# A change to a kernel

A Trainium2 kernel in raw Bass. Each change is traced through the code before it is run; then its result is given, and at the end why.

## The inputs

From the reference program:

~~~python
kernel_name = 'mk_adj_ffn_d1_adj_r2_87bd6e'
~~~

The reference program's inputs, by name, type and shape:

~~~text
x: float32 [4096, 512]
adj: float32 [4096, 4096]
L0_gnn_W_q: float32 [512, 512]
L0_gnn_b_q: float32 [512]
L0_gnn_W_k: float32 [512, 512]
L0_gnn_b_k: float32 [512]
L0_gnn_W_v: float32 [512, 512]
L0_gnn_b_v: float32 [512]
L0_ffn_routing_token: float32 [512]
L0_ffn_gamma_light: float32 [512]
L0_ffn_w1_light: float32 [512, 256]
L0_ffn_b1_light: float32 [256]
L0_ffn_w2_light: float32 [256, 512]
L0_ffn_b2_light: float32 [512]
L0_ffn_gamma_heavy: float32 [512]
L0_ffn_w1_heavy: float32 [512, 2048]
L0_ffn_b1_heavy: float32 [2048]
L0_ffn_w2_heavy: float32 [2048, 512]
L0_ffn_b2_heavy: float32 [512]
~~~

## The kernel

This version passes the check below. Parts that the changes do not touch are left out, as marked.

~~~python
from contextlib import ExitStack
import numpy as np
import concourse.bass as bass
from concourse import mybir
ALU = mybir.AluOpType
ACT = mybir.ActivationFunctionType
AX_X = mybir.AxisListType.X
F32 = mybir.dt.float32
F16 = mybir.dt.float16
I32 = mybir.dt.int32
U32 = mybir.dt.uint32
P = 128
# ... lines 13 to 32 left out
HALF = NT // 2
# ... lines 34 to 39 left out
TILES = [b for g in MEMBERS for b in g] + [HALF + b for g in reversed(MEMBERS) for b in g]
K_OF = [TILE_K[b % HALF] for b in TILES]
# ... lines 42 to 68 left out
        if K_OF[u] > FIRST:
            chain.step(last)
            chain.step(dve.match_replace(keep["spare"][:, :], top_keys[:, u, 0:FIRST], rk[:, TILES[u], 0:KEYS], 0.0))
            last = dve.max(top_keys[:, u, FIRST:MOST], keep["spare"][:, :])
    chain.step(last)
    chain.step(dve.tensor_scalar(keep["valid"][:, mine, :], top_keys[:, mine, :], 0.0, None, ALU.is_gt))
    return dve.tensor_scalar(keep["idx"][:, mine, :], top_keys[:, mine, :], -1.0, 0.0, ALU.add, ALU.max)
def count_classes(dve, chain, w, h):
    mine = slice(h * HALF, (h + 1) * HALF)
    chain.step(dve.tensor_scalar(w["dcap"][:, :], w["deg"][:, mine], float(CLASSES - 1), None, ALU.min))
    return dve.tensor_tensor(w["hot"][:, :, :], w["dcap"][:, :].unsqueeze(1).broadcast_to([P, CLASSES, HALF]),
                             w["class_f"][:, :].unsqueeze(2).broadcast_to([P, CLASSES, HALF]), ALU.is_equal)
def prefix_classes(pe, keep, ps, h):
    flat = keep["ranking"]["hot"][:, :, :].rearrange("p c i -> p (c i)")
    pe.matmul(ps[:, 0, :], keep["before"][:, :], flat, start=True, stop=True)
    return pe.matmul(ps[:, 1, :], keep["ones16"][:, :], flat, start=True, stop=True)
def rank_tokens(dve, chain, w, ps, h):
    mine = slice(h * HALF, (h + 1) * HALF)
    run, spots, rank_f, rank_i = w["run"], w["spots"], w["rank_f"], w["rank_i"]
    chain.step(dve.tensor_tensor_scan(run[:, 1:], w["ones256"][:, :], ps[:, 1, :], 0.0, ALU.mult, ALU.add))
    chain.step(dve.tensor_tensor(spots[:, :], run[:, 0:2 * P], ps[:, 0, :], ALU.add))
    chain.step(dve.tensor_tensor(spots[:, :], spots[:, :], w["hot"][:, :, :].rearrange("p c i -> p (c i)"), ALU.mult))
    chain.step(dve.tensor_reduce(rank_f[:, mine], spots[:, :].rearrange("p (c i) -> p i c", c=CLASSES), AX_X, ALU.add))
    chain.step(dve.tensor_copy(rank_i[:, mine], rank_f[:, mine]))
    dve.tensor_scalar(w["row_f"][:, :], rank_f[:, mine], float(HALF), float(h * HALF * P), ALU.mult, ALU.add)
    chain.step(dve.tensor_single_scalar(w["rank_tile"][:, :], rank_i[:, mine], 7, ALU.logical_shift_right))
    chain.step(dve.tensor_tensor(w["beyond"][:, h], run[:, HALF:HALF * CLASSES:HALF], w["caps"][:, :], ALU.is_gt))
    return dve.scalar_tensor_tensor(rank_i[:, mine], w["rank_tile"][:, :], float(1 - HALF * P), w["row_f"][:, :], ALU.mult, ALU.add)
def scatter_record(pool, w, ranktab, t):
    return pool.indirect_dma_start(out=ranktab, out_offset=bass.IndirectOffsetOnAxis(ap=w["rank_i"][:, t:t + 1], axis=0),
                                   in_=w["rec"][:, t, :], in_offset=None)
def gnn_ffn_kernel(nc, x, adj, wq, bq, wk, bk, wv_t, bv, rtok, gl, w1l, b1l, w2l, b2l,
                   gh, w1h, b1h, w2h, b2h, out):
    qytab = nc.dram_tensor("qytab", (N, 2 * D), F32).ap()
    qtab, ytab = qytab[:, 0:D], qytab[:, D:2 * D]
    qcopy = nc.dram_tensor("qcopy", (N, D), F32).ap()
    ranktab = nc.dram_tensor("ranktab", (N, REC), F32).ap()
    nattab = nc.dram_tensor("nattab", (N, 2), F32).ap()
    x1tab = nc.dram_tensor("x1tab", (N, D), F32).ap()
    y2ttab = nc.dram_tensor("y2ttab", (NT, P, KC * 2 * P), F16).ap()
    with ExitStack() as ctx:
        def sb(name, shape, dt, c=ctx):
            return c.enter_context(nc.sbuf_tensor(name, shape, dt))
        keep = {
            "wv": sb("wv", [P, KC, 2, D], F16), "bvw": sb("bvw", [P, D], F16), "b2w": sb("b2w", [P, D], F16), "ym": sb("ym", [32, D], F16),
            "ident": sb("ident", [P, P], F32), "ident16": sb("ident16", [P, P], F16),
            "zeros": sb("zeros", [P, D], F16), "ones16": sb("ones16", [P, P], F16), "c64": sb("c64", [P, P], F16),
            "ones": sb("ones_f", [P, P], F32), "before": sb("before", [P, P], F16),
            "shares": sb("shares", [P, NT, 2], F32), "tok": sb("tok", [P, NT], I32), "cs": sb("cs", [P, NT], F32),
            "overflow": sb("overflow", [P, 1], I32), "token_no": sb("token_no", [P, NT], I32),
            "w1l": sb("w1l_hl", [P, 2, KC, HL], F16), "w2l": sb("w2l_hl", [P, 2, HL // P, D], F16),
            "b1l": sb("b1l_sb", [P, HL // P], F32), "b1h": sb("b1h_sb", [P, HH // P], F32),
            "gain_h": sb("gain_h", [P, KC], F32),
        }
        keep["s"] = keep["shares"][:, :, 0]
        sem = Semaphores(nc)
        with ExitStack() as listing:
            def rows(name, shape, dt):
                return sb(name, shape, dt, listing)
            lists = {
                **keep,
                "rk": rows("rk", [P, NT, REC], F32), "top_keys": rows("top_keys", [P, NT, MOST], F32), "spare": rows("spare", [P, KEYS], F32),
                "idx": rows("idx", [P, NT, MOST], I32), "valid": rows("valid", [P, NT, MOST], F32),
                "ranking": {
                    "rec": rows("rec", [P, NT, REC], F32), "deg": rows("deg", [P, NT], F32), "listed": rows("listed", [P, NG], F32),
                    "class_f": rows("class_f", [P, CLASSES], F32), "caps": rows("caps", [P, CLASSES - 1], F32),
                    "dcap": rows("dcap", [P, HALF], F32), "hot": rows("hot", [P, CLASSES, HALF], F16),
                    "run": rows("run", [P, 2 * P + 1], F32), "spots": rows("spots", [P, 2 * P], F32), "ones256": rows("ones256", [P, 2 * P], F32),
                    "rank_f": rows("rank_f", [P, NT], F32), "rank_i": rows("rank_i", [P, NT], I32),
                    "row_f": rows("row_f", [P, HALF], F32), "rank_tile": rows("rank_tile", [P, HALF], I32),
                    "beyond": rows("beyond", [P, 2, CLASSES - 1], F32), "facts": rows("over_facts", [P, 4], F32), "over": rows("over", [P, 2], F32),
                },
            }
            scan_and_project(nc, lists, x, adj, wq, bq, wk, bk, wv_t, bv, gl, w1l, w2l, gh, b1l, b2l, b1h,
                             ytab, qtab, ranktab, sem)
            sem.done()
            attend_listed(nc, lists, rtok, qytab, ranktab, nattab, x1tab, y2ttab, sem)
        sem.done()
        overflow = nc.values_load(keep["overflow"][0:1, 0:1], min_val=0, max_val=P)
        with nc.If(overflow > 0):
# ... lines 149 to 160 stand in the diff
def scan_and_project(nc, keep, x, adj, wq, bq, wk, bk, wv_t, bv, gl, w1l, w2l, gh, b1l, b2l, b1h,
                     ytab, qtab, ranktab, sem):
    with ExitStack() as ctx:
        def sb(name, shape, dt):
            return ctx.enter_context(nc.sbuf_tensor(name, shape, dt))
        def pb(name, shape, dt):
            return ctx.enter_context(nc.psum_tensor(name, shape, dt))
        def sems(*names):
            return [sem(n) for n in names]
        adj_sb = sb("adj_sb", [P, ADJ, SEGS, SEG + FIRST], F32)
        xg = sb("xg", [P, 2, GROUP, D], F32)
        wq_sb, wk_sb = (sb(n, [P, KC, D], F32) for n in ("wq_sb", "wk_sb"))
        wv_sb, w1l_raw, w2l_raw = wq_sb, wk_sb[:, 0:2, :].rearrange("p a (b n) -> p (a b) n", n=HL), wk_sb[:, 2:4, :]
        bq_sb, bk_sb, gl_sb, gh_sb, gain_l, u32 = (sb(n, [P, KC], F32) for n in ("bq_sb", "bk_sb", "gl_sb", "gh_sb", "gain_l", "u32"))
        bq_wide = sb("bq_wide", [P, KC, P], F32)
        bv_sb, b2_sb, half_row = sb("bv_sb", [P, D], F32), sb("b2_sb", [P, D], F32), sb("half_row", [P, 3, D], F16)
        m32 = sb("m32", [P, 2, D], F32)
        m_hl, u_hl = sb("m_hl", [P, KC, 2, D], F16), sb("u_hl", [P, KC, 2], F16)
        wrow, c_ms = sb("wrow", [P, D], F16), sb("c_ms", [P, P], F16)
        c0 = sb("c0", [P, 1], F32)
        w = keep["ranking"]
        rec, deg, listed = w["rec"], w["deg"], w["listed"]
        ones8, half_pow = sb("ones8", [P, FIRST], F32), sb("half_pow", [P, 1], F32)
        jbase_i, jbase = sb("jbase_i", [P, KEYS], I32), sb("jbase", [P, KEYS], F32)
        class_i, third = sb("class_i", [P, CLASSES], I32), sb("third", [P, 1], F32)
        part_i, hi_mask, lo_mask = sb("part_i", [P, 1], I32), sb("hi_mask", [P, 1], F32), sb("lo_mask", [P, 1], F32)
        stats, mv = sb("stats", [P, 2, GROUP, 6], F32), sb("mv", [P, 2, GROUP, 2], F32)
        var_eps, rstd = sb("var_eps", [P, 2, GROUP], F32), sb("rstd", [P, 2, GROUP], F32)
        y32 = sb("y32", [P, 4, D], F32)
        y_rows = sb("y_rows", [P, 3, 2, D], F16)
        y_t = sb("y_t", [P, 3, 2, KC, P], F16)
        q32 = sb("q32", [P, 4, D], F32)
        c_part = sb("c_part", [P, 2, GROUP], F32)
        counted_junk = sb("counted_junk", [P, N], F16)
        raw = sb("raw", [P, 2, GROUP, KEYS], U32)
        spot = sb("spot", [P, GROUP, KEYS], F32)
        ym_hi, ym_lo, ym_part = (sb(n, [32, D], F16) for n in ("ym_hi", "ym_lo", "ym_part"))
        ps_q = [pb(f"ps_q{i}", [P, D], F32) for i in range(2)]
        ps_t = [pb(f"ps_t{i}", [P, 2 * KC, P], F16) for i in range(2)]
        ps_v = pb("ps_v", [P, 16 + 2 * GROUP], F32)
        ps_c = [pb("ps_c", [P, GROUP, 2], F32), ps_v[:, 16:].rearrange("p (s e) -> p s e", s=GROUP)]
        ps_y = pb("ps_y", [P, D], F32)
        ps_r = pb("ps_r", [P, 2, 2 * P], F32)
        qk_in, bqk_in, gains_in, bv_in, wv_in, light_in, biases_in = sems(
            "qk_in", "bqk_in", "gains_in", "bv_in", "wv_in", "light_in", "biases_in")
        x_in, adj_in = [sem("x_in0"), sem("x_in1")], [sem(f"adj_in{r}") for r in range(ADJ)]
        y_out, q_out = [sem(f"y_out{r}") for r in range(4)], [sem(f"q_out{r}") for r in range(4)]
        rank_out, rk_in = sem("rank_out0"), sem("rk_in0")
        pool0, consts, dve0, act0 = sems("pool0", "consts", "dve0", "act0")
        bq_ready, m_done, m_copied, m_ready, vec_done, w_done, w_high, rows_ready, u_ready = sems(
            "bq_ready", "m_done", "m_copied", "m_ready", "vec_done", "w_done", "w_high", "rows_ready", "u_ready")
        split_high, split_low = sems("split_high", "split_low")
        scanned, entries_counted, keyed = sems("scanned", "entries_counted", "keyed")
        var_ready, rstd_ready, y_ready, rows_high, rows_low, rows_used = sems(
            "var_ready", "rstd_ready", "y_ready", "rows_high", "rows_low", "rows_used")
        t_full, t_left, q_full, q_left, c_full, c_read = sems("t_full", "t_left", "q_full", "q_left", "c_full", "c_read")
        class_ready, prefixed, ranked = sems("class_ready", "prefixed", "ranked")
        summed, mean_high, noted, mean_rows, idx_ready, prep = sems("summed", "mean_high", "noted", "mean_rows", "idx_ready0", "prep0")
        x_groups = x.rearrange("(g s p) d -> g p s d", s=GROUP, p=P)
        adj_tiles = adj.rearrange("(t p) (r j) -> t p r j", p=P, r=SEGS)
        rank_halves = ranktab.rearrange("(h p b) n -> h p (b n)", h=2, p=P)
        y_tiles, q_tiles = ytab.rearrange("(t p) d -> t p d", p=P), qtab.rearrange("(t p) d -> t p d", p=P)
        with nc.Block() as block:
            @block.sync
            def _(sp):
                def load_x(g):
                    wait(sp, y_ready, GROUP * (g - 1))
                    sp.dma_start(xg[:, g % 2], x_groups[g]).then_inc(x_in[g % 2], 16)
                def load_adj(t):
                    wait(sp, scanned, t - ADJ + 1)
                    wait(sp, entries_counted, t - ADJ + 1)
                    sp.dma_start(adj_sb[:, t % ADJ, :, 0:SEG], adj_tiles[t]).then_inc(adj_in[t % ADJ], 16)
                def store_y(t):
                    sp.wait_ge(y_ready, t + 1)
                    sp.dma_start(y_tiles[t], y32[:, t % 4]).then_inc(y_out[t % 4], 16)
                def store_q(t):
                    sp.wait_ge(q_left, t + 1)
                    sp.dma_start(q_tiles[t], q32[:, t % 4]).then_inc(q_out[t % 4], 16)
                sp.dma_start(wk_sb[:, :, :], wk.rearrange("(c p) k -> p c k", p=P)).then_inc(qk_in, 16)
                sp.dma_start(wq_sb[:, :, :], wq.rearrange("(c p) k -> p c k", p=P)).then_inc(qk_in, 16)
# ... lines 241 to 253 left out
                for step in range(STEPS):
# ... lines 255 to 264 left out
                            sp.dma_start(t[:, :], s.rearrange("(c p) -> p c", p=P),
                                         allow_slow_non_contiguous=True).then_inc(biases_in, 16)
                    for t in x_at(step):
                        store_y(t)
                        if t % GROUP == GROUP - 1 and t // GROUP + 2 < NG:
                            load_x(t // GROUP + 2)
                    for t in x_at(step - 3):
                        store_q(t)
                    if step == RECORDS0_STEP:
                        sp.wait_ge(rank_out, 16 * HALF)
                        sp.dma_start(keep["rk"][:, 0:HALF, :].rearrange("p b n -> p (b n)"), rank_halves[0]).then_inc(rk_in, 16)
                for t in x_at(STEPS - 3) + x_at(STEPS - 2) + x_at(STEPS - 1):
                    store_q(t)
                sp.wait_ge(biases_in, 32)
                for r in range(4):
                    sp.wait_ge(y_out[r], 16 * NT // 4)
                    sp.wait_ge(q_out[r], 16 * NT // 4)
            @block.gpsimd
            def _(pool):
                ch = Chain(pool, pool0)
                pool.memset(adj_sb[:, :, :, SEG:SEG + FIRST], 1.0).then_inc(consts, 1)
                pool.memset(ones8[:, :], 1.0).then_inc(consts, 1)
                ch.step(pool.memset(keep["ident"][:, :], 0.0))
                ch.step(pool.affine_select(out=keep["ident"][:, :], in_=keep["ident"][:, :], compare_op=ALU.not_equal,
                                           fill=1.0, base=0, pattern=[[-1, P]], channel_multiplier=1))
                pool.tensor_copy(keep["ident16"][:, :], keep["ident"][:, :])
                pool.memset(keep["ones16"][:, :], 1.0)
                pool.memset(keep["c64"][:, :], YS)
                pool.memset(c_ms[:, :], MS)
                pool.memset(wrow[:, :], 0.0)
                pool.memset(keep["bvw"][:, :], 0.0)
                pool.memset(keep["b2w"][:, :], 0.0)
                pool.memset(half_pow[:, :], -0.5)
                pool.memset(keep["zeros"][:, :], 0.0).then_inc(consts, 1)
                pool.memset(keep["ones"][:, :], 1.0)
                pool.memset(w["ones256"][:, :], 1.0)
                pool.iota(jbase_i[:, :], pattern=[[2 * SEG, SEGS], [0, FIRST]], base=2, channel_multiplier=0)
                pool.iota(class_i[:, :], pattern=[[-1, CLASSES]], base=CLASSES - 1, channel_multiplier=0)
                pool.iota(part_i[:, :], pattern=[[0, 1]], base=0, channel_multiplier=1)
                pool.iota(keep["token_no"][:, :], pattern=[[P, NT]], base=0, channel_multiplier=1)
                for c in range(CLASSES - 1):
                    pool.memset(w["caps"][:, c:c + 1], float(room(CLASSES - 1 - c)))
                ch.step(pool.memset(keep["before"][:, :], 1.0))
                pool.affine_select(out=keep["before"][:, :], in_=keep["before"][:, :], compare_op=ALU.is_gt, fill=0.0, base=0,
                                   pattern=[[1, P]], channel_multiplier=-1).then_inc(consts, 1)
                def powers(g):
                    pool.wait_ge(var_ready, g + 1)
                    pool.tensor_tensor(rstd[:, g % 2], var_eps[:, g % 2], half_pow[:, :].broadcast_to([P, GROUP]),
                                       ALU.pow).then_inc(rstd_ready, 1)
                def normalise(t):
                    g, s = t // GROUP, t % GROUP
                    if s == 0:
                        powers(g)
                        pool.wait_ge(rstd_ready, g + 1)
                    wait(pool, y_out[t % 4], 16 * (t // 4))
                    wait(pool, rows_high, t - 3)
                    wait(pool, rows_low, t - 3)
                    pool.tensor_scalar(y32[:, t % 4], xg[:, g % 2, s], mv[:, g % 2, s, 0:1], rstd[:, g % 2, s:s + 1],
                                       ALU.subtract, ALU.mult).then_inc(y_ready, 1)
                def low_rows(t):
                    pool.wait_ge(rows_high, t + 1)
                    pool.tensor_tensor(y_rows[:, t % 3, 1, :], y32[:, t % 4], y_rows[:, t % 3, 0, :],
                                       ALU.subtract).then_inc(rows_low, 1)
                def low_wv():
                    pool.wait_ge(split_high, 1)
                    pool.tensor_tensor(keep["wv"][:, :, 1, :], wv_sb[:, :, :], keep["wv"][:, :, 0, :], ALU.subtract).then_inc(split_low, 1)
                def low_light():
                    pool.wait_ge(split_high, 2)
                    pool.tensor_tensor(keep["w1l"][:, 1], w1l_raw[:, :, :], keep["w1l"][:, 0], ALU.subtract).then_inc(split_low, 1)
                    pool.wait_ge(split_high, 3)
                    pool.tensor_tensor(keep["w2l"][:, 1], w2l_raw[:, :, :], keep["w2l"][:, 0], ALU.subtract).then_inc(split_low, 1)
                def scatter(t):
                    if t == 0:
                        pool.wait_ge(ranked, 1)
                        pool.wait_ge(keyed, HALF // GROUP)
                        pool.wait_ge(c_read, HALF // GROUP)
                        pool.wait_ge(noted, 1)
                    scatter_record(pool, w, ranktab, t).then_inc(rank_out, 16)
                normalise(0)
                for t in range(NT):
                    if t + 1 < NT:
                        normalise(t + 1)
                    low_rows(t)
                    if t == 10:
# ... lines 349 to 358 stand in the diff
                ch = Chain(dve, dve0)
                def statistics(g):
                    dve.wait_ge(x_in[g % 2], 16 * (g // 2 + 1))
                    wait(dve, y_ready, GROUP * (g - 1))
                    for s in range(GROUP):
                        last = dve.bn_stats(stats[:, g % 2, s], xg[:, g % 2, s])
                    ch.step(last)
                    for s in range(GROUP):
                        last = dve.bn_aggr(mv[:, g % 2, s], stats[:, g % 2, s])
                    ch.step(last)
                    dve.tensor_scalar(var_eps[:, g % 2], mv[:, g % 2, :, 1], EPS_LN, 1.0 / (YS * YS), ALU.add,
                                      ALU.mult).then_inc(var_ready, 1)
                def undo(g):
                    mine = slice(g * GROUP, (g + 1) * GROUP)
                    dve.wait_ge(rstd_ready, g + 1)
                    dve.tensor_copy(rec[:, mine, MEAN], mv[:, g % 2, :, 0])
                    dve.reciprocal(rec[:, mine, SIGMA], rstd[:, g % 2])
                def scan(t):
                    dve.wait_ge(adj_in[t % ADJ], 16 * (t // ADJ + 1))
                    for r in range(SEGS):
                        last = dve.max_index(raw[:, t // GROUP % 2, t % GROUP, r * FIRST:(r + 1) * FIRST], ones8[:, :],
                                             adj_sb[:, t % ADJ, r, :])
                    last.then_inc(scanned, 1)
                def keys(g):
                    dve.wait_ge(scanned, GROUP * (g + 1))
                    ch.step(dve.scalar_tensor_tensor(spot[:, :, :], raw[:, g % 2], 2.0, jbase[:, :].unsqueeze(1).broadcast_to([P, GROUP, KEYS]),
                                                     ALU.mult, ALU.add))
                    mine = rec[:, g * GROUP:(g + 1) * GROUP, 0:KEYS]
                    dve.scalar_tensor_tensor(mine, raw[:, g % 2], float(SEG), spot[:, :, :], ALU.is_lt, ALU.mult).then_inc(keyed, 1)
                    dve.wait_ge(keyed, g + 1)
                    ch.step(dve.tensor_scalar(spot[:, :, :], mine, 0.0, None, ALU.is_gt, ALU.add, accum_out=listed[:, g:g + 1]))
                def low_m(kc):
                    dve.wait_ge(m_copied, 2 * kc + 2)
                    dve.tensor_tensor(m_hl[:, kc, 1, :], m32[:, kc % 2, :], m_hl[:, kc, 0, :], ALU.subtract).then_inc(m_ready, 1)
                def vectors():
                    dve.wait_ge(vec_done, 1)
                    dve.tensor_scalar(c0[:, :], ps_v[:, 8:9], ZS, None, ALU.mult)
                    ch.step(dve.tensor_scalar(u32[:, :], ps_v[:, 0:4], MS, None, ALU.mult))
                    ch.step(dve.tensor_copy(u_hl[:, :, 0], u32[:, :]))
                    dve.tensor_tensor(u_hl[:, :, 1], u32[:, :], u_hl[:, :, 0], ALU.subtract).then_inc(u_ready, 1)
                    dve.wait_ge(w_high, 2)
                    dve.scalar_tensor_tensor(wrow[32:33, :], ps_r[32:33, :, :].rearrange("p a b -> p (a b)"), YS, half_row[32:33, 0, :],
                                             ALU.mult, ALU.subtract).then_inc(rows_ready, 1)
                def shift(g):
                    dve.wait_ge(c_full, g + 1)
                    ch.step(dve.tensor_scalar(c_part[:, g % 2], ps_c[g % 2][:, :, 0], ZS / (YS * MS), c0[:, 0:1], ALU.mult, ALU.add))
                    dve.scalar_tensor_tensor(rec[:, g * GROUP:(g + 1) * GROUP, SHIFT], ps_c[g % 2][:, :, 1], ZS / (YS * MS),
                                             c_part[:, g % 2], ALU.mult, ALU.add).then_inc(c_read, 1)
                dve.wait_ge(consts, 4)
                dve.tensor_copy(jbase[:, :], jbase_i[:, :])
                dve.tensor_copy(w["class_f"][:, :], class_i[:, :])
                dve.tensor_copy(rec[:, :, TOKEN], keep["token_no"][:, :]).then_inc(noted, 1)
                dve.tensor_copy(keep["shares"][:, :, 1], keep["token_no"][:, :])
                dve.tensor_scalar(hi_mask[:, :], part_i[:, :], 0.0, None, ALU.is_equal)
                dve.tensor_scalar(lo_mask[:, :], part_i[:, :], 1.0, None, ALU.is_equal)
                dve.memset(w["run"][:, 0:1], 0.0)
                dve.memset(keep["top_keys"][:, :, :], 0.0)
                ch.step(dve.tensor_scalar(third[:, :], part_i[:, :], 2.0, None, ALU.is_equal))
                ch.step(dve.tensor_tensor(hi_mask[:, :], hi_mask[:, :], third[:, :], ALU.add))
                for step in range(STEPS):
                    if step < NT:
                        scan(step)
                    if step == 0:
                        dve.wait_ge(bqk_in, 32)
                        dve.tensor_copy(bq_wide[:, :, :], bq_sb[:, :].unsqueeze(2).broadcast_to([P, KC, P])).then_inc(bq_ready, 1)
                        statistics(0)
                        low_m(0)
                        low_m(1)
                    if step == 1:
                        low_m(2)
                        low_m(3)
                    if step == 2:
                        vectors()
                    if step == 3:
                        dve.wait_ge(gains_in, 32)
                        dve.tensor_scalar(keep["gain_h"][:, :], gh_sb[:, :], YS, None, ALU.mult)
                        dve.tensor_scalar(gain_l[:, :], gl_sb[:, :], YS, None, ALU.mult).then_inc(u_ready, 1)
                        dve.wait_ge(w_high, 6)
                        dve.scalar_tensor_tensor(keep["bvw"][32:33, :], bv_sb[32:33, :], YS, half_row[32:33, 1, :],
                                                 ALU.mult, ALU.subtract).then_inc(rows_ready, 1)
# ... lines 439 to 442 left out
                    for t in x_at(step + 2):
                        if t % GROUP == 0 and t > 0:
                            statistics(t // GROUP)
                    for t in x_at(step):
                        if t % GROUP == GROUP - 1:
                            undo(t // GROUP)
                    for t in x_at(step - 3):
                        if t % GROUP == GROUP - 1:
                            shift(t // GROUP)
                    if step == RANK0_STEP:
                        dve.wait_ge(entries_counted, HALF)
                        count_classes(dve, ch, w, 0).then_inc(class_ready, 1)
                    if step == RANK0_STEP + 2:
                        dve.wait_ge(prefixed, 1)
                        rank_tokens(dve, ch, w, ps_r, 0).then_inc(ranked, 1)
                dve.wait_ge(rk_in, 16)
                dve.tensor_copy(keep["tok"][:, 0:HALF], keep["rk"][:, 0:HALF, TOKEN])
                for g in range(NG // 2):
                    choose_rows(dve, ch, keep, g).then_inc(idx_ready, 1)
                dve.wait_ge(mean_high, 1)
                ch.step(dve.scalar_tensor_tensor(ym_lo[:, :], ps_y[0:32, :], 1.0 / N, ym_hi[:, :], ALU.mult, ALU.subtract))
                ch.step(dve.tensor_scalar(ym_part[:, :], ym_hi[:, :], hi_mask[0:32, :], None, ALU.mult))
                dve.scalar_tensor_tensor(keep["ym"][:, :], ym_lo[:, :], lo_mask[0:32, :], ym_part[:, :], ALU.mult, ALU.add)
                for t in x_at(STEPS - 3) + x_at(STEPS - 2) + x_at(STEPS - 1):
                    if t % GROUP == GROUP - 1:
                        shift(t // GROUP)
                dve.wait_ge(c_read, NG)
                dve.tensor_copy(keep["cs"][:, :], rec[:, :, SHIFT])
            @block.scalar
            def _(act):
                ch = Chain(act, act0)
                def leave_m(kc):
                    act.wait_ge(m_done, kc + 1)
                    wait(act, m_ready, kc - 1)
                    act.activation(m32[:, kc % 2, :], ps_q[kc % 2][:, :], ACT.Copy, scale=MS).then_inc(m_copied, 1)
                    act.wait_ge(m_copied, 2 * kc + 1)
                    act.activation(m_hl[:, kc, 0, :], m32[:, kc % 2, :], ACT.Copy).then_inc(m_copied, 1)
                def count(t):
                    act.wait_ge(adj_in[t % ADJ], 16 * (t // ADJ + 1))
                    wait(act, entries_counted, t)
                    act.activation(counted_junk[:, :].rearrange("p (r j) -> p r j", r=SEGS), adj_sb[:, t % ADJ, :, 0:SEG].bitcast(U32),
                                   ACT.Sign, accum_out=deg[:, t:t + 1]).then_inc(entries_counted, 1)
                def high_rows(t):
                    act.wait_ge(y_ready, t + 1)
                    wait(act, rows_used, t - 2)
                    act.activation(y_rows[:, t % 3, 0, :], y32[:, t % 4], ACT.Copy).then_inc(rows_high, 1)
                def leave_turned(t):
                    act.wait_ge(t_full, t + 1)
                    wait(act, q_full, t - 2)
                    act.activation(y_t[:, t % 3].rearrange("p e k t -> p (e k t)"), ps_t[t % 2][:, :, :].rearrange("p m t -> p (m t)"),
                                   ACT.Copy).then_inc(t_left, 1)
                def leave_q(t):
                    act.wait_ge(q_full, t + 1)
                    wait(act, q_out[t % 4], 16 * (t // 4))
                    act.activation(q32[:, t % 4], ps_q[t % 2][:, :], ACT.Copy, scale=1.0 / MS).then_inc(q_left, 1)
                def high_bias_rows():
                    act.wait_ge(w_done, 1)
                    act.wait_ge(consts, 4)
                    w = ps_r[:, :, :].rearrange("p a b -> p (a b)")
                    act.activation(wrow[0:1, :], w[0:1, :], ACT.Copy, scale=YS).then_inc(w_high, 1)
                    act.activation(half_row[32:33, 0, :], w[32:33, :], ACT.Copy, scale=YS).then_inc(w_high, 1)
                    act.wait_ge(bv_in, 64)
                    act.activation(keep["bvw"][0:1, :], bv_sb[0:1, :], ACT.Copy, scale=YS).then_inc(w_high, 1)
                    act.activation(half_row[32:33, 1, :], bv_sb[32:33, :], ACT.Copy, scale=YS).then_inc(w_high, 1)
                    act.activation(keep["b2w"][0:1, :], b2_sb[0:1, :], ACT.Copy, scale=YS).then_inc(w_high, 1)
                    act.activation(half_row[32:33, 2, :], b2_sb[32:33, :], ACT.Copy, scale=YS).then_inc(w_high, 1)
                def split_wv():
                    act.wait_ge(wv_in, 16)
                    ch.step(act.activation(wv_sb[:, :, :], wv_sb[:, :, :], ACT.Copy, scale=YS))
                    act.activation(keep["wv"][:, :, 0, :], wv_sb[:, :, :], ACT.Copy).then_inc(split_high, 1)
                def split_light():
                    act.wait_ge(light_in, 32)
                    act.wait_ge(u_ready, 2)
                    for kc in range(KC):
                        last = act.activation(w1l_raw[:, kc, :], w1l_raw[:, kc, :], ACT.Copy, scale=gain_l[:, kc:kc + 1])
                    ch.step(last)
                    act.activation(keep["w1l"][:, 0], w1l_raw[:, :, :], ACT.Copy).then_inc(split_high, 1)
                    ch.step(act.activation(w2l_raw[:, :, :], w2l_raw[:, :, :], ACT.Copy, scale=YS))
                    act.activation(keep["w2l"][:, 0], w2l_raw[:, :, :], ACT.Copy).then_inc(split_high, 1)
                for step in range(STEPS):
                    for t in x_at(step):
                        high_rows(t)
                    if step < NT:
                        count(step)
                    if step == 0:
                        leave_m(0)
                        leave_m(1)
                    if step == 1:
                        leave_m(2)
                        leave_m(3)
                    if step == 2:
                        high_bias_rows()
                    for t in x_at(step):
                        leave_turned(t)
                    if step == 10:
                        split_wv()
                    if step == 11:
                        split_light()
                    for t in x_at(step - 2):
                        leave_q(t)
                act.wait_ge(summed, 1)
                act.activation(ym_hi[:, :], ps_y[0:32, :], ACT.Copy, scale=1.0 / N).then_inc(mean_high, 1)
                for t in x_at(STEPS - 2) + x_at(STEPS - 1):
                    leave_q(t)
            @block.tensor
            def _(pe):
                pe.wait_ge(qk_in, 32)
                for kc in range(KC):
                    if kc >= 2:
                        pe.wait_ge(m_copied, 2 * (kc - 1))
                    for d in range(KC):
                        last = pe.matmul(ps_q[kc % 2][:, :], wq_sb[:, d, kc * P:(kc + 1) * P], wk_sb[:, d, :],
                                         start=(d == 0), stop=(d == KC - 1))
                    last.then_inc(m_done, 1)
                pe.wait_ge(bqk_in, 32)
                pe.wait_ge(bq_ready, 1)
                for kc in range(KC):
                    for d in range(KC):
                        pe.matmul(ps_v[:, kc:kc + 1], wq_sb[:, d, kc * P:(kc + 1) * P], bk_sb[:, d:d + 1],
                                  start=(d == 0), stop=(d == KC - 1))
                for d in range(KC):
                    last = pe.matmul(ps_v[:, 8:9], bq_wide[:, d, :], bk_sb[:, d:d + 1], start=(d == 0), stop=(d == KC - 1))
                last.then_inc(vec_done, 1)
                for d in range(KC):
                    last = pe.matmul(ps_r[:, :, :].rearrange("p a b -> p (a b)"), bq_wide[:, d, :], wk_sb[:, d, :],
                                     start=(d == 0), stop=(d == KC - 1))
                last.then_inc(w_done, 1)
                pe.wait_ge(consts, 4)
                pe.matmul(ps_y[:, :], keep["ones16"][:, :], keep["zeros"][:, :], start=True, stop=False, skip_group_check=True)
                def turn(t):
                    pe.wait_ge(rows_low, t + 1)
                    pe.wait_ge(rows_high, t + 1)
                    wait(pe, t_left, t - 1)
                    for m in range(2 * KC):
                        last = pe.transpose(ps_t[t % 2][:, m, :], y_rows[:, t % 3, m // KC, m % KC * P:(m % KC + 1) * P], keep["ident16"][:, :])
                    last.then_inc(t_full, 1)
                    for e in range(2):
                        last = pe.matmul(ps_y[:, :], keep["ones16"][:, :], y_rows[:, t % 3, e, :], start=False, stop=False,
                                         skip_group_check=True)
                    last.then_inc(rows_used, 1)
                def queries(t):
                    g, s = t // GROUP, t % GROUP
                    if t == 0:
                        pe.wait_ge(m_ready, KC)
                        pe.wait_ge(u_ready, 1)
                        pe.wait_ge(rows_ready, 1)
                        pe.wait_ge(w_high, 1)
                    pe.wait_ge(t_left, t + 1)
                    wait(pe, q_left, t - 1)
                    if s == 0:
                        wait(pe, c_read, g - 1)
                    for c in range(KC):
                        for e, f in PASSES:
                            pe.matmul(ps_q[t % 2][:, :], y_t[:, t % 3, e, c, :], m_hl[:, c, f, :],
                                      start=(c == 0 and e + f == 0), stop=False, skip_group_check=True)
                        pe.matmul(ps_c[g % 2][:, s, :], y_t[:, t % 3, 0, c, :], u_hl[:, c, :], start=(c == 0), stop=False,
                                  skip_group_check=True)
                        last = pe.matmul(ps_c[g % 2][:, s, 0:1], y_t[:, t % 3, 1, c, :], u_hl[:, c, 0:1], start=False,
                                         stop=(c == KC - 1), skip_group_check=True)
                    if s == GROUP - 1:
                        last.then_inc(c_full, 1)
                    pe.matmul(ps_q[t % 2][:, :], c_ms[:, :], wrow[:, :], start=False, stop=True, skip_group_check=True).then_inc(q_full, 1)
                def sum_up():
                    pe.matmul(ps_y[:, 0:1], keep["ones16"][:, :], keep["zeros"][:, 0:1], start=False, stop=True,
                              skip_group_check=True).then_inc(summed, 1)
                for step in range(STEPS):
                    for t in x_at(step):
                        turn(t)
                    for t in x_at(step - 1):
                        queries(t)
                    if step == RANK0_STEP + 1:
                        pe.wait_ge(class_ready, 1)
                        prefix_classes(pe, keep, ps_r, 0).then_inc(prefixed, 1)
                    if step == X_STEP[NT - 1]:
                        sum_up()
                for t in x_at(STEPS - 1):
                    queries(t)
RING = 41
QR, XR, X1R, QP = 5, 5, 5, 8
DIAGS = 19
JUNK = 2
LEAD = 4
OWN, MIX, TURN_MIX, VALUES, NORM, TURN_Y2, LEAVE_Y2 = 2, 4, 5, 6, 10, 11, 11
# ... lines 626 to 643 left out
def attend_listed(nc, keep, rtok, qytab, ranktab, nattab, x1tab, y2ttab, sem):
# ... lines 645 to 647 left out
    with ExitStack() as ctx:
# ... lines 649 to 697 left out
        with nc.Block() as block:
            @block.sync
            def _(sp):
# ... lines 701 to 707 left out
                sp.wait_ge(rank_out, 16 * HALF)
                sp.dma_start(rk[:, HALF:NT, :].rearrange("p b n -> p (b n)"), rank_halves[1]).then_inc(rk_in, 16)
# ... lines 710 to 719 left out
            def _(pool):
# ... lines 721 to 740 left out
                for u in range(NT):
                    gather(u)
                    if u >= FIRST_SCATTER:
                        for t in range(SCATTERED * (u - FIRST_SCATTER), min(HALF, SCATTERED * (u - FIRST_SCATTER + 1))):
                            if t == 0:
                                pool.wait_ge(ranked, 1)
                            scatter_record(pool, w, ranktab, HALF + t).then_inc(rank_out, 16)
# ... lines 748 to 884 left out
            def _(dve):
                soften, preps, normed = Chain(dve, soft), Chain(dve, prep), Chain(dve, norm)
                def choose(g):
                    if g == NG // 2:
                        dve.wait_ge(rk_in, 16)
                        dve.tensor_copy(keep["tok"][:, HALF:NT], rk[:, HALF:NT, TOKEN])
# ... lines 891 to 1305 left out
        before = sb("before_f", [P, P], F32)
# ... lines 1307 to 1817 left out
~~~

## The check

Each version is built for the chip and then run in the instruction-level simulator with its race detector on. The run must end, and the outputs must be finite and agree with the reference within bounds. A version can fail by a data race, a semaphore race, a deadlock, NaN or inf, wrong values, a read of memory that it has not written, or a refusal by the build. The simulator fills memory that was never written with NaN and refuses most reads of bytes that still belong to an earlier tile.

## Change 1, to the kernel above

~~~diff
--- before.py
+++ after.py
@@ -149,12 +149,10 @@
             attend_all(nc, keep, x, adj, rtok, ytab, qtab, qcopy, nattab, x1tab, y2ttab, sem)
         feed_forward(nc, keep, y2ttab, x1tab, nattab, w1h, w2h, b2h, out, sem)
 ADJ = 4
-FIRST_X, X_STEPS = 4, 27
+FIRST_X, X_STEPS = 4, 19
 X_STEP = [FIRST_X + t * X_STEPS // NT for t in range(NT)]
 STEPS = NT + 3
 RANK0_STEP = HALF + 1
-SCATTER0_STEP = X_STEP[HALF - 1] + 4
-PER_SCATTER = 3
 RECORDS0_STEP = NT - 2
 def x_at(step):
     return [t for t in range(NT) if X_STEP[t] == step]
@@ -349,10 +347,8 @@
                         low_wv()
                     if t == 12:
                         low_light()
-                    n = PER_SCATTER * (X_STEP[t] - SCATTER0_STEP)
-                    if X_STEP[t] != X_STEP[t - 1] and 0 <= n < HALF:
-                        for m in range(n, min(HALF, n + PER_SCATTER)):
-                            scatter(m)
+                for m in range(HALF):
+                    scatter(m)
                 pool.wait_ge(rank_out, 16 * HALF)
             @block.vector
             def _(dve):
~~~

### Trace

1. The hunks in order.
   - Constants: `X_STEPS` goes from 27 to 19, so `X_STEP` and every `x_at(...)` change on all five engines. `SCATTER0_STEP` and `PER_SCATTER` go.
   - gpsimd queue: the paced `scatter(m)` calls inside `for t in range(NT)` go. All HALF scatters now run after that loop, before `pool.wait_ge(rank_out, 16 * HALF)`. They touch `ranktab`, `rank_i`, `rec`, `rank_out`.

2. Size of NT. `run[:, 1:]` has 2P = 256 columns, and `hot` holds CLASSES*HALF, so HALF divides 256. The old last step 4 + (NT-1)*27//NT must be below NT+3, which excludes NT = 16. With NT = 64, the old pacing starts at 4+13+4 = 21 and gives steps 21..30, at most 30 scatters of 32, so `rank_out` would never reach 16*HALF. NT = 32, HALF = 16, STEPS = 35.

3. New schedule, 4 + 19t//32: t=0,1 at step 4; 2,3 at 5; 4,5 at 6; 6 at 7; 7,8 at 8; 9,10 at 9; 11 at 10; 12,13 at 11; 31 at 22. The old one gave 0,1 at 4; 2 at 5; 3 at 6; 4 at 7.

4. Do the late scatters block sync? At step 30 sync waits `rank_out` >= 256. The pool loop needs `y_out` and x groups, whose stores and loads sync now issues by step 22. `ranked` comes from Vector at step 19. The four waits at `t == 0` of `scatter` are kept, with `rank_out` still counted 16 per scatter. The move alone closes no cycle.

5. Does a pair of tiles in each of steps 4, 5 and 6 fit the ps_q and y_t rings? `leave_turned(t)` waits `q_full` >= t-2. `queries(t)` waits `q_left` >= t-1. ScalarE runs `leave_q` for `x_at(step - 2)` after `leave_turned` for `x_at(step)`. TensorE runs `queries` for `x_at(step - 1)`.
   - Step 4: `turn(0)`, `turn(1)`; `leave_turned(0)` and `(1)` pass, since the q_full bounds are not positive.
   - Step 5: TensorE runs turn(2), turn(3), queries(0), queries(1). The q_left bounds are -1 and 0. `q_full` becomes 2. `leave_turned(2)` needs 0, `leave_turned(3)` needs 1, so both pass. ScalarE's `x_at(3)` is empty, so `q_left` is 0.
   - Step 6, ScalarE: `leave_turned(4)` needs q_full >= 2 and passes. `leave_turned(5)` needs q_full >= 3, which is queries(2).
   - Step 6, TensorE: turn(4) waits t_left >= 3 and turn(5) waits t_left >= 4; both are met. Then queries(2) waits `q_left` >= 1, which only `leave_q(0)` supplies.
   - `leave_q(0)` sits in ScalarE step 6 (`x_at(4)`), behind the blocked `leave_turned(5)`.

6. Can the queue go round that block? ScalarE's queue is strict FIFO by the Trainium skill's PSUM page, and `act.wait_ge` holds the later instructions. `q_left` is incremented only in `leave_q`, `q_full` only in `queries`. The cycle is leave_turned(5) → queries(2) → leave_q(0) → leave_turned(5). It holds on every schedule.

7. Is the old version free of it? There step 6 holds only t=3: `leave_turned(3)` needs q_full >= 1, given by queries(0) at step 5. Then `leave_q(0)` runs and frees queries(2). The change to 19 makes the cycle.

8. The pool's weight splits form a second place. At `t == 10` the pool waits `split_high` >= 1 in `low_wv`, before low_rows(11). ScalarE reaches `split_wv` at step 10 after leave_turned(11), which needs t_full 12, so turn(11), so `rows_low` >= 12, so low_rows(11). That is another cycle, later than step 6. In the old schedule step 10 held t=8, which is below 10.

9. Other places. `sum_up` moves to step 22, after turn(31). The tail `x_at(STEPS - k)` lists are empty, and all queries, shifts and q stores fall inside the loop by step 25. The lines left out in sync's step loop issue loads; no printed line lets them raise `q_left` or `q_full`.

10. Weighing. The step 6 cycle between ScalarE and TensorE is met first and is certain. Step 10's cycle comes second. No unordered access or bad value shows before them. The forecast is a hang with ScalarE waiting on `q_full` and TensorE on `q_left`.

Verdict before the run: it deadlocks (chance of passing: 2 in 100).

### Result

The version deadlocked.

~~~text
DeadlockException: Deadlock detected!
simulate(): machine quiescent with 51 timeline(s) still parked — deadlock:
  core 0 I-107: parked on SemWait { wait: SyncWait { sync_type: semaphore, id: 139, ant_name: Some("entries_counted"), wait_mode: sem_ge_imm, wait_value: Some(8), wait_reg: None }, receive_overhead_ns: 0 }
  core 0 I-1174: parked on SemWait { wait: SyncWait { sync_type: semaphore, id: 149, ant_name: Some("q_full"), wait_mode: sem_ge_imm, wait_value: Some(3), wait_reg: None }, receive_overhead_ns: 8 }
  core 0 I-1690: parked on SemWait { wait: SyncWait { sync_type: semaphore, id: 150, ant_name: Some("q_left"), wait_mode: sem_ge_imm, wait_value: Some(1), wait_reg: None }, receive_overhead_ns: 29 }
[cut]
~~~

## Trying a fix

Step 5 names it: I-1174 is `leave_turned(5)` waiting for `q_full` 3, and I-1690 is `queries(2)` waiting for `q_left` 1. ScalarE must run `leave_q` first. Step 8's `low_wv` cycle, and `low_light`'s alike at step 11, need later pool tiles.

~~~diff
--- before.py
+++ after.py
@@ -344,7 +344,7 @@
                         normalise(t + 1)
                     low_rows(t)
-                    if t == 10:
+                    if t == 11:
                         low_wv()
-                    if t == 12:
+                    if t == 13:
                         low_light()
                 for m in range(HALF):
@@ -529,4 +529,6 @@
                     if step == 2:
                         high_bias_rows()
+                    for t in x_at(step - 2):
+                        leave_q(t)
                     for t in x_at(step):
                         leave_turned(t)
@@ -535,6 +537,4 @@
                     if step == 11:
                         split_light()
-                    for t in x_at(step - 2):
-                        leave_q(t)
                 act.wait_ge(summed, 1)
                 act.activation(ym_hi[:, :], ps_y[0:32, :], ACT.Copy, scale=1.0 / N).then_inc(mean_high, 1)
~~~

With `leave_q(0)` and `leave_q(1)` ahead of `leave_turned(5)`, `queries(2)` can run; every later pair repeats that order. `low_wv` now follows `low_rows(11)` and `low_light` follows `low_rows(13)`, which the splits at steps 10 and 11 need. No buffer wait or count changes. `mv` stays safe if GROUP is 4: `statistics(g + 2)` comes a step after `undo(g)`. The remaining risk is an early wait in the sync lines left out. Chance of passing: 86 in 100.

The patched version passed the check.

The pass confirms that the two moves together end the deadlock, with 19 and the late scatters kept; it was not run on a chip. The patch cures the fault. It gives up some freedom on ScalarE: `leave_turned` now stands behind the `q_full` and `q_out` waits of `leave_q`. The `low_wv` and `low_light` hunk was not tested alone, so its need rests on the code.

## Why change 1 failed

The deciding rule comes from the code: an instruction behind an unmet wait in its own engine's stream cannot supply that wait's increment. With 27, step 6 held only tile 3, whose bound of 1 was met before `leave_q(0)`. A chip would hang too: the Trainium skill's PSUM page states strict FIFO for ScalarE and program-order matmuls. The chip was not run.

The trace in hindsight. The forecast was right. Step 5 decided it and step 6 closed the cycle. Recounted, step 1 is false where it says that every `x_at(...)` changes on all five engines: the printed gpsimd stream calls no `x_at`, and its only uses of `X_STEP` are in the removed scatter lines. Not every list changes either: `x_at(4)` holds tiles 0 and 1 with 27 and with 19. The forecast does not rest on it.

The second fault, in step 8, also holds by the code, though the failing run stopped before it. The patched version does not have it: the pool enters `low_wv` after `low_rows(11)`, which `leave_turned(11)` needs before `split_wv`.

The pass also settles step 4 for the simulator, as the scatters stay after the loop. Step 9 left unprinted sync lines open; the pass shows no deadlock there.

To carry over. When a schedule constant packs more tiles into a step of an unrolled pipeline, recompute every wait that the step's tiles now meet, a wait between two tiles such as the one in `low_wv` included. Check that the increments it counts do not depend, directly or through another engine, on an instruction placed later in the waiting engine's stream.
